# A change to a kernel

A Trainium2 kernel in raw Bass. Each change is traced through the code before it is run; then its result is given, and at the end why.

## The inputs

From the reference program:

~~~python
kernel_name = 'mk_adaln_d1_jaxref_r4_1663d6'
~~~

The reference program's inputs, by name, type and shape:

~~~text
L0_attn_hidden_states: float32 [2, 2048, 512]
L0_attn_in_proj_w: float32 [2048, 512]
L0_attn_conv_w: float32 [1024, 1, 4]
L0_attn_conv_b: float32 [1024]
L0_attn_x_proj_w: float32 [160, 1024]
L0_attn_dt_proj_w: float32 [1024, 128]
L0_attn_dt_proj_b: float32 [1024]
L0_attn_A_log: float32 [1024, 16]
L0_attn_D: float32 [1024]
L0_attn_out_proj_w: float32 [512, 1024]
L0_ffn_factors: float32 [8, 512, 512]
L0_ffn_bias: float32 [512]
L0_c: float32 [2, 512]
L0_wmod: float32 [512, 3072]
~~~

## The kernel

This version passes the check below. Parts that the changes do not touch are left out, as marked.

~~~python
from contextlib import ExitStack
import itertools
import math
import concourse.bass as bass
from concourse import mybir
F32 = mybir.dt.float32
ALU = mybir.AluOpType
ACT = mybir.ActivationFunctionType
P = 128
BATCH, SEQ, DIM = 2, 2048, 512
E, N, TAPS, RANK_DT = 1024, 16, 4, 128
RANK = 8
EPS = 1e-5
ROWS = 256
LB = ROWS // P
CHUNKS = BATCH * SEQ // ROWS
KD = DIM // P
KE = E // P
PAIRS = KE // 2
UNITS = N * PAIRS
STEPS = UNITS // 2
BANKS = 3
# ... lines 23 to 29 stand in the diff
H_LATE = 3
M_AT = (2, 2)
IN_AT = ((2, 3, 4, 5, 7, 8, 9, 10), (1, 3, 4, 5, 8, 9, 10, 11))
TAP_AT = ({5: 0, 7: 1, 10: 2, 12: 3}, {5: 0, 7: 1, 11: 2, 13: 3})
# ... lines 34 to 43 stand in the diff
POOLED = FIRST_POOL + FOLD_POOL + EVERY_POOL * (CHUNKS - 2)
FINAL = CHUNKS - 1
CONV_B, DT_B, SKIP, A_AT = TAPS, TAPS + 1, TAPS + 2, TAPS + 3
CHAN = A_AT + N
SA, CA, SB, CB = range(4)
STAGED = [0, 1, 3, 4, 2, 5]
# ... lines 50 to 52 left out
NORMS = 2 + LB
# ... lines 54 to 56 left out
def wait(eng, sem, value):
    if value > 0:
        eng.wait_ge(sem, value)
# ... lines 60 to 62 left out
    return DVE_TAPS if c else TAPS - 1
def tap_start(c, q):
    return 2 * (PAIRS * c + q) * DVE_TAPS + 2 * (TAPS - 1 - DVE_TAPS) * (PAIRS if c else q)
def quad_of(unit):
    return unit // QUAD, unit % QUAD
def closes_pair(quad):
# ... lines 69 to 81 stand in the diff
def count(flags):
# ... lines 83 to 90 stand in the diff
    c, g = quad // QUADS, quad % QUADS
# ... lines 92 to 97 stand in the diff
    banks = []
    for unit in ALL_UNITS:
        banks.append(unit if unit < BANKS else banks[FREED[unit - BANKS]])
    return banks
def slot_table():
    slots, slot = [], 0
# ... lines 104 to 109 left out
FIRST_SLOT = slot_table()
def slots_of(quad):
    return range(FIRST_SLOT[quad], FIRST_SLOT[quad] + POOLED[quad])
def turned_before(quad):
    before = quad - 1
    while before >= 0 and set(slots_of(quad)).isdisjoint(slots_of(before)):
        before -= 1
    return before + 1
def build(nc, x, win_m, xp_t, dt_t, wo_t, chan, cond_t, wmod, factors, bias, out):
    x_rows = x.rearrange("b (n t p) d -> b n p t d", t=LB, p=P)
    out_rows = out.rearrange("b (n t p) d -> b n p t d", t=LB, p=P)
# ... lines 121 to 124 left out
    bank_of, freed_as = bank_table(), FREED
    ffn_dram = nc.dram_tensor("ffn_scratch", (HALVES, P, 2 * DIM), F32).ap()
    wo_dram = nc.dram_tensor("wo_scratch", (PAIRS, P, 2 * DIM), F32).ap()
    bc_dram = nc.dram_tensor("bc_scratch", (2, 2, N * ROWS), F32).ap()
    with ExitStack() as ctx:
        def sb(name, shape):
            return ctx.enter_context(nc.sbuf_tensor(name, shape, F32))
        def bank(name):
            return ctx.enter_context(nc.psum_tensor(name, [P, 512], F32))
        def sem(name):
            return ctx.enter_context(nc.semaphore(name))
# ... lines 136 to 141 left out
        ident = sb("ident", [P, P])
# ... lines 143 to 150 left out
        small = sb("small", [P, 3, LB])
        bias_in = sb("bias_in", [P, KD])
        bias_col = sb("bias_col", [P, KD, BATCH])
        xa = sb("xa", [P, LB, DIM])
# ... lines 155 to 162 left out
        bc_s = tanh_s[0:2 * N, ROWS:2 * ROWS]
        stat_a = sb("stat_a", [P, LB, 6])
        mv_a = sb("mv_a", [P, LB, 2])
        nrm_a = sb("nrm_a", [P, 2, LB])
        dt = sb("dt", [P, DT_PAIRS, 2, ROWS])
        u = sb("u", [P, U_PAIRS, 2, ROWS])
        b_all = sb("b_all", [P, N, ROWS])
        c_all = sb("c_all", [P, N, ROWS])
# ... lines 171 to 176 stand in the diff
        column = sb("column", [P, N, KE])
        y_rows = sb("y_rows", [P, LB, E])
        xc = sb("xc", [P, LB, DIM])
        yg = sb("yg", [P, KE, ROWS])
        z2 = pre_z[:, 0:LB * DIM].rearrange("p (t d) -> p t d", t=LB)
        stat_c = sb("stat_c", [P, LB, 6])
        mv_c = sb("mv_c", [P, LB, 2])
        nrm_c = sb("nrm_c", [P, 2, LB])
# ... lines 185 to 191 left out
        cond_all = xc[:, :, :].rearrange("p t d -> p (t d)").rearrange("p (k b q) -> p k b q", k=KD, b=BATCH)
        decay = [bank(f"decay{i}") for i in range(BANKS)]
        y_bank = bank("y_bank")
        bank_a = [bank(f"bank_a{i}") for i in range(2)]
        bank_c = [bank(f"bank_c{i}") for i in range(2)]
        ub_made, decay_made, scanned = sem("ub_made"), sem("decay_made"), sem("scanned")
# ... lines 198 to 203 stand in the diff
        a_free = [sem(f"a_free{i}") for i in range(2)]
        c_full = [sem(f"c_full{i}") for i in range(2)]
        c_free = [sem(f"c_free{i}") for i in range(2)]
        xa_loaded, bn_a, stats_a, norm_a, z_a = sem("xa_loaded"), sem("bn_a"), sem("stats_a"), sem("norm_a"), sem("z_a")
        pre_made, tap_done, tapped, diag_made, tanh_h_made, skip_made = sem("pre_made"), sem("tap_done"), sem("tapped"), sem("diag_made"), sem("tanh_h_made"), sem("skip_made")
        pair_read = sem("pair_read")
        dt_made, u_made = sem("dt_made"), sem("u_made")
        h_loaded = [sem(f"h_loaded{i}") for i in range(H_TILES)]
        z_loaded = [sem(f"z_loaded{i}") for i in range(Z_TILES)]
        h_used, z_used = sem("h_used"), sem("z_used")
        bc_stored, h_copied = sem("bc_stored"), sem("h_copied")
        b_loaded = [sem(f"b_loaded{i}") for i in range(2)]
        c_loaded = [sem(f"c_loaded{i}") for i in range(2)]
        fac_added = sem("fac_added")
        ffn_loaded, bias_loaded, ffn_stored = sem("ffn_loaded"), sem("bias_loaded"), sem("ffn_stored")
        wo_scaled, ffn_scaled = sem("wo_scaled"), sem("ffn_scaled")
        wo_kept, wo_stored, ffn_kept, gate_turned = sem("wo_kept"), sem("wo_stored"), sem("ffn_kept"), sem("gate_turned")
        xc_loaded, bn_c, stats_c, norm_c, z_c = sem("xc_loaded"), sem("bn_c"), sem("stats_c"), sem("norm_c"), sem("z_c")
        tanh_g_made, out_stored = sem("tanh_g_made"), sem("out_stored")
        small_loaded, xp_loaded, wo_loaded = sem("small_loaded"), sem("xp_loaded"), sem("wo_loaded")
        stage_loaded = [sem(f"stage_loaded{i}") for i in range(2)]
        stage_used = [sem(f"stage_used{i}") for i in range(2)]
        consts_made, rate_exp, cond_tanh, prep = sem("consts_made"), sem("rate_exp"), sem("cond_tanh"), sem("prep")
        bias_scaled, mods_copied, mods_turned = sem("bias_scaled"), sem("mods_copied"), sem("mods_turned")
        b_spread, b_first, c_first = sem("b_spread"), sem("b_first"), sem("c_first")
        u_first, ub_first = sem("u_first"), sem("ub_first")
        sums_out, norm_l, shift_l, z_l, h2_made = sem("sums_out"), sem("norm_l"), sem("shift_l"), sem("z_l"), sem("h2_made")
        mods_made, rows_abs, rows_sign, rows_made, ident_set = sem("mods_made"), sem("rows_abs"), sem("rows_sign"), sem("rows_made"), sem("ident_set")
        a_jobs, a_frees, c_jobs = A_JOBS[0] * CHUNKS, A_FREES * CHUNKS, C_JOBS * (CHUNKS - 1)
        block = ctx.enter_context(nc.Block())
        def h_lane(c, q):
            return bank_c[q % 2] if c == 0 and q >= 2 else bank_a[q % 2]
        def rows_of(view, c):
            return view[c // PER, c % PER]
        def wait_u(eng, pairs):
            if pairs == 1:
                eng.wait_ge(u_first, 1)
            else:
                wait(eng, u_made, pairs - 1)
# ... lines 243 to 246 left out
        def _(sp):
# ... lines 248 to 251 left out
            def store_bc(c, par):
                sp.wait_ge(a_free[1], A_FREES * c + 4)
                sp.dma_start(bc_dram[par].rearrange("i (n r) -> (i n) r", n=N), bc_s[:, :]).then_inc(bc_stored, 16)
            def load_b(c, par, h):
                if c:
                    sp.wait_ge(ub_made, QUADS * c - 2 * (1 - h) - 1)
                    wait(sp, column_made, SEAM_COLUMNS * seam_count(c - 1))
                sp.wait_ge(bc_stored, 16 * c + 16)
                n0 = h * N // 2
                src = bc_dram[par, 0:1, n0 * ROWS:(n0 + N // 2) * ROWS].to_broadcast([P, N * ROWS // 2])
                sp.dma_start(b_all[:, n0:n0 + N // 2, :].rearrange("p n r -> p (n r)"), src).then_inc(b_loaded[h], 16)
            def load_c(c, par, h):
                if c:
                    sp.wait_ge(multiplied, products_after(UNITS * c - (1 if h else N // 2 + 1)))
                    sp.wait_ge(pooled, QUADS * c - 2 * (1 - h))
                sp.wait_ge(bc_stored, 16 * c + 16)
                n0 = h * N // 2
                src = bc_dram[par, 1:2, n0 * ROWS:(n0 + N // 2) * ROWS].to_broadcast([P, N * ROWS // 2])
                sp.dma_start(c_all[:, n0:n0 + N // 2, :].rearrange("p n r -> p (n r)"), src).then_inc(c_loaded[h], 16)
# ... lines 271 to 310 left out
            def load_quad(dst, i, at, loaded):
                src = bc_dram[0, i:i + 1, at * QUAD * ROWS:(at + 1) * QUAD * ROWS].to_broadcast([P, QUAD * ROWS])
                sp.dma_start(dst[:, at * QUAD:(at + 1) * QUAD, :].rearrange("p n r -> p (n r)"), src).then_inc(loaded, 16)
# ... lines 314 to 332 left out
            def load_xc(c):
# ... lines 334 to 336 left out
                wait(sp, out_stored, 16 * c)
# ... lines 338 to 400 left out
            for t in range(LB):
                sp.wait_ge(c_free[t], c_jobs + 2)
                sp.dma_start(rows_of(out_rows, FINAL)[:, t, :], xc[:, t, :]).then_inc(out_stored, 16)
# ... lines 404 to 406 left out
        def _(pool):
            pool.memset(ident[:, :], 1.0).then_inc(ident_set, 1)
# ... lines 409 to 418 left out
            def deviations(c, mv, nrm, done, normed, used):
                pool.wait_ge(done, c + 1)
                wait(pool, used, c)
# ... lines 422 to 428 left out
            def make_u(c, q):
                pair, k = PAIRS * c + q, slice(2 * q, 2 * q + 2)
                pool.wait_ge(dt_made, pair + 1)
                pool.tensor_tensor(u[:, pair % U_PAIRS, :, :], dt[:, pair % DT_PAIRS, :, :], hc[:, k, :], ALU.mult).then_inc(u_made, 1)
            def carry_seam(c, half):
                es = slice(KE // 2 * half, KE // 2 * (half + 1))
                pool.wait_ge(seam_decay, 2 * seam_count(c) - 1 + half)
                pool.wait_ge(carried, carries_after(UNITS * (c - 1) + N * es.stop // 2 - 1))
# ... lines 437 to 444 left out
            def make_ub(quad):
# ... lines 446 to 453 left out
                wait(pool, scanned, QUAD * (quad - UB_RING + 1))
# ... lines 455 to 458 left out
            def multiply_c(quad):
# ... lines 460 to 466 left out
                pool.wait_ge(scanned, last + 1)
                pool.wait_ge(carried, carries_after(last))
# ... lines 469 to 472 left out
            def add_factor(r):
                pool.wait_ge(ffn_loaded, 16)
                wait(pool, fac_added, 16 * (r - 1))
                pool.dma_start(ffn[:, :, :], fac_v[r], accum_op=ALU.add).then_inc(fac_added, 16)
            def keep_wo(i):
# ... lines 478 to 480 left out
                wait(pool, wo_stored, 16 * i)
# ... lines 482 to 487 left out
            def keep_ffn(i):
# ... lines 489 to 492 left out
                wait(pool, ffn_stored, 16 * i)
# ... lines 494 to 509 left out
            def one_round(c, par, la, lc):
                for g in range(QUADS):
# ... lines 512 to 543 left out
                    if la is not None and g == 12:
                        make_u(c + 1, 0)
                    if la is not None and (c + 1) % PER and g == 13:
# ... lines 547 to 550 left out
            for t in range(LB):
                pool.wait_ge(stats_c, FINAL + 1 + t)
                if t == 0:
                    pool.wait_ge(z_c, FINAL)
# ... lines 555 to 558 left out
        def _(act):
            def keep_carry(unit):
                quad, i = quad_of(unit)
                pair, n = parts(unit)
                q, k = pair % PAIRS, POOLED[quad]
                if on_dve(unit):
# ... lines 565 to 570 stand in the diff
                        return
# ... lines 572 to 577 stand in the diff
                if n == 0:
                    act.wait_ge(marked, pair + 1)
                if unit >= BANKS:
                    before = freed_as[unit - BANKS]
# ... lines 582 to 587 stand in the diff
                                          dt[:, pair % DT_PAIRS, j, :], ACT.Exp, scale=decay_rate[:, e, n:n + 1])
                last.then_inc(decay_made, 1)
            def mark_starts(pair):
                wait_u(act, pair + 1)
                act.activation(dt[:, pair % DT_PAIRS, :, 0], small[:, 2, :], ACT.Copy).then_inc(marked, 1)
            def normalize(c, nrm, src, dst, chain, done):
                act.wait_ge(chain, NORMS * c + NORMS)
                for t in range(LB):
                    last = act.activation(dst[:, t, :], src[:, t, :], ACT.Identity,
                                          bias=nrm[:, 1, t:t + 1], scale=nrm[:, 0, t:t + 1])
                last.then_inc(done, 1)
            def modulate(src, dst, j, b, shift, scale):
                for i in range(2):
                    k = 2 * j + i
                    last = act.activation(dst[:, k, :], src[:, i * ROWS:(i + 1) * ROWS], ACT.Identity,
                                          bias=mods[:, shift, k, b:b + 1], scale=mods[:, scale, k, b:b + 1])
# ... lines 604 to 606 left out
            def modulate_before(c, j):
# ... lines 608 to 611 left out
                modulate(bank_a[j], hT[c % H_RING], j, c // PER, SA, CA).then_inc(a_free[j], 1)
            def copy_h(c, q):
                i, bk = q % 2, h_lane(c, q)
                h = bk[:, :].rearrange("p (j r) -> p j r", j=2)
                pair = slice(2 * q, 2 * q + 2)
# ... lines 617 to 622 left out
                elif c:
                    act.wait_ge(tapped, PAIRS * (c - 1) + q - 1)
                step = 3 * (PAIRS * c + q)
                act.activation(pre[i][:, :, 0:TAPS - 1], hist[c // PER][:, pair, :], ACT.Copy).then_inc(h_copied, 1)
                act.activation(pre[i][:, :, TAPS - 1:], h, ACT.Copy).then_inc(h_copied, 1)
                act.wait_ge(h_copied, step + 1)
                act.activation(hist[c // PER][:, pair, :], h[:, :, ROWS - TAPS + 1:], ACT.Copy).then_inc(h_copied, 1)
                act.wait_ge(h_copied, step + 3)
                for j in range(2):
                    e = 2 * q + j
                    last = act.activation(h[:, j, :], h[:, j, :], ACT.Identity,
                                          bias=conv[:, e, TAPS:TAPS + 1], scale=conv[:, e, TAPS - 1:TAPS])
# ... lines 635 to 645 left out
            def skip(c, q):
                pair = PAIRS * c + q
                act.wait_ge(a_free[q % 2], A_FREES * c + 2 + q // 2)
                wait(act, skip_turned, pair - 1)
                for j in range(2):
                    e = 2 * q + j
                    last = act.activation(skipped[:, q % 2, j, :], hc[:, e, :], ACT.Identity, scale=ch[:, e, SKIP:SKIP + 1])
                last.then_inc(skip_made, 1)
            def copy_y(pair):
# ... lines 655 to 660 stand in the diff
                    act.wait_ge(c_full[q % 2], C_JOBS * (c - 1) + 3 + q // 2)
                elif q == 2:
                    act.wait_ge(wo_scaled, PAIRS)
                act.activation(y_rows[:, :, 2 * q * P:2 * (q + 1) * P], y_bank[:, :].rearrange("p (t e) -> p t e", t=LB),
                               ACT.Copy).then_inc(y_copied, 1)
            def copy_dt(c):
                act.wait_ge(a_full[0], A_JOBS[0] * c + 4)
                act.activation(dtr[:, :], bank_a[0][:, 0:ROWS], ACT.Copy).then_inc(a_free[0], 1)
            def copy_bc(c):
                act.wait_ge(a_full[1], A_JOBS[1] * c + 4)
                wait(act, bc_stored, 16 * c)
                act.activation(bc_s[:, :], bank_a[1][0:2 * N, 0:ROWS], ACT.Copy).then_inc(a_free[1], 1)
            def soft_dt(c, q):
                pair = PAIRS * c + q
                act.wait_ge(a_full[q % 2], A_JOBS[q % 2] * c + 5 + q // 2)
                wait_u(act, pair - DT_PAIRS + 1)
                wait(act, decay_made, N * (pair - DT_PAIRS + 1))
                for j in range(2):
                    e, src = 2 * q + j, bank_a[q % 2][:, j * ROWS:(j + 1) * ROWS]
                    last = act.activation(dt[:, pair % DT_PAIRS, j, :], src, ACT.Softplus, bias=ch[:, e, DT_B:DT_B + 1])
                last.then_inc(dt_made, 1)
            def add_seam(quad):
                c, g = quad // QUADS, quad % QUADS
# ... lines 684 to 686 left out
                act.activation(ub[:, quad % UB_RING, :, :, 0], carry[:, n:n + QUAD, 2 * q:2 * q + 2], ACT.Copy).then_inc(ub_seamed, 1)
            def make_column(c, q, ns=slice(0, N)):
                pair = PAIRS * c + q
                act.wait_ge(u_made, pair)
                if q == 0:
                    act.wait_ge(b_loaded[2 * ns.start // N], 16 * c + 16)
                wait(act, seam_added, SEAM_ADDS * (seam_count(c) - 1))
                for j in range(2):
                    last = act.activation(column[:, ns, 2 * q + j], b_all[:, ns, 0], ACT.Identity,
                                          scale=u[:, pair % U_PAIRS, j, 0:1])
                last.then_inc(column_made, 1)
            def seam_decays(c, half):
                act.wait_ge(dt_made, PAIRS * c + 2 * half + 2)
                wait(act, seam_made, 2 * seam_count(c - 1) - 1 + half if seam_count(c - 1) else 0)
# ... lines 701 to 704 left out
            def tanh_gate(c, q):
# ... lines 706 to 712 left out
                act.activation(tanh_s[:, :], bank_c[q % 2][:, :], ACT.Tanh, scale=0.5).then_inc(tanh_g_made, 1)
            def tanh_gate_last(q):
                act.wait_ge(a_full[q % 2], a_jobs + q // 2 + 1)
                if q == 0:
                    act.wait_ge(bc_stored, 16 * CHUNKS)
                    act.wait_ge(a_full[1], a_jobs)
                    act.wait_ge(c_free[1], C_JOBS * (FINAL - 1) + 2)
                else:
                    act.wait_ge(a_free[(q - 1) % 2], a_frees + (q - 1) // 2 + 1)
                act.activation(tanh_s[:, :], bank_a[q % 2][:, :], ACT.Tanh, scale=0.5).then_inc(tanh_g_made, 1)
# ... lines 723 to 733 left out
            def rows_absolute(i, factor):
                for b in range(BATCH):
                    act.wait_ge(rows_sign, BATCH * i + b + 1)
                    act.activation(bank_c[b][:, :], bank_c[b][:, :], ACT.Abs, scale=2.0 * factor).then_inc(rows_abs, 1)
            act.wait_ge(small_loaded, 32)
            act.activation(decay_rate[:, :, :], ch[:, :, A_AT:], ACT.Exp).then_inc(rate_exp, 1)
            act.activation(cond_s[:, :, :], cond[:, :, :], ACT.Tanh, scale=0.5).then_inc(cond_tanh, 1)
# ... lines 741 to 757 left out
            def one_round(c, par, la, lc):
                for s in range(STEPS):
                    a = s - H_LATE if c == 0 else s
                    step = STEPS * c + s
                    pair = 2 * step // N
# ... lines 763 to 787 left out
                    if c % PER and s == 1:
                        make_column(c, 0, slice(N // 2, N))
# ... lines 790 to 795 left out
                    if lc is not None and s in (1, 3, 5):
# ... lines 797 to 799 left out
                    if la is not None:
# ... lines 801 to 814 left out
                        if s == 28 and (c + 1) % PER:
                            make_column(c + 1, 0, slice(0, N // 2))
                    if c + 2 < CHUNKS and s == 30:
                        z_before(c + 2)
                    if lc is not None:
                        if s == 22:
                            z_after(c - 1)
# ... lines 822 to 827 stand in the diff
                        tanh_gate_last({20: 0, 21: 1, 23: 2, 25: 3}[s])
            rounds(one_round)
            for i in range(UNITS * CHUNKS - BANKS, UNITS * CHUNKS):
                keep_carry(freed_as[i])
            copy_y(PAIRS * CHUNKS - 1)
            for t in range(LB):
                act.wait_ge(shift_l, t + 1)
                act.activation(z2[:, t, :], xc[:, t, :], ACT.Identity,
                               bias=nrm_c[:, 1, t:t + 1], scale=nrm_c[:, 0, t:t + 1]).then_inc(z_l, 1)
            for t in range(LB):
                act.wait_ge(a_full[t], a_jobs + 5)
                for k in range(KD):
                    made = act.activation(hT[(FINAL + 1) % H_RING][:, k, t * P:(t + 1) * P], bank_a[t][:, k * P:(k + 1) * P], ACT.Identity,
                                          bias=mods[:, SB, k, BATCH - 1:BATCH],
                                          scale=mods[:, CB, k, BATCH - 1:BATCH])
                made.then_inc(h2_made, 1)
        @block.tensor
        def _(pe):
            def turn_skip(pair):
                pe.wait_ge(skip_made, pair + 1)
                wait(pe, y_copied, pair)
                for j in range(2):
                    for t in range(LB):
                        at = (2 * t + j) * P
                        last = pe.matmul(y_bank[:, at:at + P], skipped[:, pair % 2, j, t * P:(t + 1) * P], ident[:, :],
                                         start=(j == 0 and t == 0), stop=False, is_transpose=True, skip_group_check=True)
                last.then_inc(skip_turned, 1)
            def turn_state(tile, last_of_pair):
                for j in range(2):
                    for t in range(LB):
                        at = (2 * t + j) * P
                        last = pe.matmul(y_bank[:, at:at + P], tile[:, j, t * P:(t + 1) * P], ident[:, :],
                                         start=False, stop=last_of_pair, is_transpose=True, skip_group_check=True)
                return last
            def turn_on_dve(unit):
                if on_dve(unit):
# ... lines 864 to 869 stand in the diff
                for i in range(k):
                    last = turn_state(state_p[:, slot + i, :, :], False)
                last.then_inc(turned_p, 1)
            def turn_closing(step):
                quad = step // 2
                if step % 2 == 0 and quad >= 2 and not closes_pair(quad - 2):
                    turn_on_pool(quad - 2)
                if step % 2 == 0 and quad and closes_pair(quad - 1):
                    turn_on_pool(quad - 1)
                    turn_on_dve(2 * step - 1)
            def turn_states(step):
                quad = step // 2
                first = quad % (N // QUAD) == 0
                if step % 2 and first:
                    turn_skip(quad // (N // QUAD))
                    turn_on_dve(2 * step - 2)
# ... lines 886 to 896 stand in the diff
                        last = pe.transpose(bank_a[j][:, i * ROWS + t * P:i * ROWS + (t + 1) * P],
                                            xa[:, t, k * P:(k + 1) * P], ident[:, :])
                last.then_inc(a_full[j], 1)
            def project_in(dst, tile, hTc, j):
                for k in range(KD):
                    last = pe.matmul(dst[:, j * ROWS:(j + 1) * ROWS], tile[:, k, :], hTc[:, k, :],
                                     start=(k == 0), stop=(k == KD - 1))
                return last
            def add_tap(c, q):
# ... lines 906 to 908 left out
                for j in range(2):
                    for i, k in enumerate(PE_TAPS):
                        last = pe.matmul(h_lane(c, q)[:, j * ROWS:(j + 1) * ROWS], tap_diag[:, i, 2 * q + j, :],
                                         pre[q % 2][:, j, k:k + ROWS], start=False, stop=(k == TAPS - 2),
                                         skip_group_check=True)
                last.then_inc(tapped, 1)
            def project_h(c, q, j):
                if j == 0 and c == 0 and q >= 2:
                    pe.wait_ge(mods_made, 2)
                elif j == 0:
# ... lines 919 to 923 left out
                for k in range(KD):
                    last = pe.matmul(h_lane(c, q)[:, j * ROWS:(j + 1) * ROWS], win_h[i % H_TILES][:, k, :], hT[c % H_RING][:, k, :],
                                     start=(k == 0 and j == 0), stop=(k == KD - 1), skip_group_check=True)
# ... lines 927 to 947 left out
            def expand_dt(c, q):
                pe.wait_ge(a_free[q % 2], A_FREES * c + 4)
                if q >= 2:
                    pe.wait_ge(dt_made, PAIRS * c + q - 1)
# ... lines 952 to 956 left out
            def project_gate(c, q, j):
                if j == 0:
                    wait(pe, c_free[q % 2], C_JOBS * c + q // 2)
# ... lines 960 to 987 left out
            def turn_z(c, j):
                pe.wait_ge(z_c, c + 1)
                pe.wait_ge(c_free[j], C_JOBS * c + 5)
                for i in range(2):
                    for t in range(LB):
                        k = 2 * j + i
                        last = pe.transpose(bank_c[j][:, i * ROWS + t * P:i * ROWS + (t + 1) * P],
                                            z2[:, t, k * P:(k + 1) * P], ident[:, :])
                last.then_inc(c_full[j], 1)
            def spread_bias(t, b):
                for k in range(KD):
                    pe.matmul(bank_c[t][:, k * P:(k + 1) * P], bias_col[:, k, b:b + 1].to_broadcast([P, P]), ident[:, :],
                              start=(k == 0), stop=False, is_transpose=True, skip_group_check=True)
            def turn_gate():
                pe.wait_ge(rows_made, 2 * BATCH)
                for k in range(KD):
                    for b in range(BATCH):
                        at = k * BATCH + b
                        last = pe.matmul(bank_c[0][:, at:at + 1], gb[0:BATCH, b, k * P:(k + 1) * P], ident[0:BATCH, 0:1],
# ... lines 1007 to 1016 left out
            def project_ffn(c, t, ks):
                for k in ks:
                    last = pe.matmul(bank_c[t][:, :], hT[c % H_RING][:, k, t * P:(t + 1) * P], ffn[:, k, :],
                                     start=False, stop=(k == KD - 1), skip_group_check=True)
                if k == KD - 1:
                    last.then_inc(c_full[t], 1)
            def project_gate_last(q, j):
# ... lines 1024 to 1029 stand in the diff
                pe.wait_ge(z_loaded[i % Z_TILES], 16 * (i // Z_TILES + 1))
                made = project_in(bank_a[q % 2], win_z[i % Z_TILES], hT[FINAL % H_RING], j)
                made.then_inc(a_full[q % 2] if j else z_used, 1)
            def turn_sums_last(q):
                pe.wait_ge(y_copied, PAIRS * FINAL + q + 1)
                pe.wait_ge(a_free[q % 2], a_frees + 2 + q // 2)
                for j in range(2):
                    for t in range(LB):
                        m = 2 * q + j
                        made = pe.transpose(bank_a[q % 2][:, j * ROWS + t * P:j * ROWS + (t + 1) * P],
                                            y_rows[:, t, m * P:(m + 1) * P], ident[:, :])
# ... lines 1041 to 1049 left out
            def turn_z_last(t):
                pe.wait_ge(z_l, t + 1)
                pe.wait_ge(a_free[t], a_frees + 4)
                for k in range(KD):
                    made = pe.transpose(bank_a[t][:, k * P:(k + 1) * P], z2[:, t, k * P:(k + 1) * P], ident[:, :])
                made.then_inc(a_full[t], 1)
            def spread_b(i):
                if i == 0:
                    pe.wait_ge(a_free[1], 4)
                for j in range(2):
                    n = 2 * i + j
                    last = pe.matmul(bank_c[i][:, j * ROWS:(j + 1) * ROWS], ident[0:2 * N, n:n + 1].to_broadcast([2 * N, P]),
# ... lines 1062 to 1117 left out
            def one_round(c, par, la, lc):
                for s in range(STEPS):
# ... lines 1120 to 1173 left out
                    if lc is not None:
# ... lines 1175 to 1178 left out
                    if lc is not None:
                        for q, at in enumerate((9, 10, 11, 12)):
                            if s == at:
                                project_out(c - 1, 0, q)
                        for q, at in enumerate((13, 15, 15, 15)):
                            if s == at:
# ... lines 1185 to 1188 left out
                        if s == 23:
                            ffn_bias(c - 1, 0)
                            project_ffn(c - 1, 0, (0,))
                        if s == 23:
                            project_ffn(c - 1, 0, (1, 2, 3))
                        if s == 26:
# ... lines 1195 to 1200 stand in the diff
                    if la is not None:
                        if 28 <= s <= 31:
                            project_gate(c, (s - 28) // 2, s % 2)
                    else:
                        if s in (17, 18, 20, 22):
                            q = {17: 0, 18: 1, 20: 2, 22: 3}[s]
# ... lines 1207 to 1218 left out
            turn_on_pool(QUADS * CHUNKS - 2)
            turn_on_pool(QUADS * CHUNKS - 1)
            turn_on_dve(UNITS * CHUNKS - 1)
# ... lines 1222 to 1226 left out
            for t in range(LB):
# ... lines 1228 to 1230 left out
            for t in range(LB):
                pe.wait_ge(h2_made, t + 1)
                for k in range(KD):
                    made = pe.matmul(bank_c[t][:, :], hT[(FINAL + 1) % H_RING][:, k, t * P:(t + 1) * P], ffn[:, k, :],
                                     start=False, stop=(k == KD - 1), skip_group_check=True)
                made.then_inc(c_full[t], 1)
        @block.vector
        def _(dve):
            def scan(unit):
                quad, i = quad_of(unit)
                bk = decay[bank_of[unit]]
                dve.wait_ge(decay_made, unit + 1)
                if unit < QUAD:
                    dve.wait_ge(ub_first, unit + 1)
                elif i == 0 and quad // QUADS % PER:
                    dve.wait_ge(ub_seamed, seamed_count(quad))
                elif i == 0:
# ... lines 1248 to 1253 stand in the diff
                    dst = state_p[:, FIRST_SLOT[quad] + i - on_pool(quad)[0], :, :].rearrange("p j r -> p (j r)")
                dve.tensor_tensor_scan(dst, bk[:, :],
                                       ub[:, quad % UB_RING, i, :, :].rearrange("p j r -> p (j r)"),
                                       0.0, ALU.mult, ALU.add).then_inc(scanned, 1)
            def multiply_c(unit):
                if not on_dve(unit):
                    return
                n, i, bk = unit % N, products_after(unit) - 1, decay[bank_of[unit]]
                if unit < QUAD:
                    dve.wait_ge(c_first, 16)
                elif unit % UNITS < N:
                    dve.wait_ge(c_loaded[2 * n // N], 16 * (unit // UNITS) + 16)
                wait(dve, turned_d, i - D_RING + 1)
                dve.wait_ge(scanned, unit + 1)
                dve.tensor_tensor(sc_d[:, i % D_RING, :, :], bk[:, :].rearrange("p (j r) -> p j r", j=2),
                                  c_all[:, n:n + 1, :].to_broadcast([P, 2, ROWS]), ALU.mult).then_inc(multiplied, 1)
            def stats(c, src, stat, bn, used):
                wait(dve, used, c)
                for t in range(LB):
                    last = dve.bn_stats(stat[:, t, :], src[:, t, :])
                last.then_inc(bn, 1)
            def means(c, stat, mv, bn, done, normed):
                dve.wait_ge(bn, c + 1)
                wait(dve, normed, NORMS * c)
                for t in range(LB):
                    last = dve.bn_aggr(mv[:, t, :], stat[:, t, :])
                last.then_inc(done, 1)
            def shifts(c, mv, nrm, normed):
                dve.wait_ge(normed, NORMS * c + 2)
                for t in range(LB):
# ... lines 1284 to 1288 left out
            def taps(c, q):
                bk = h_lane(c, q)
# ... lines 1291 to 1298 left out
            def silu_before(c, q):
                dve.wait_ge(tanh_h_made, PAIRS * c + q + 1)
                wait(dve, skip_made, PAIRS * (c - 1) + q + 1)
# ... lines 1302 to 1312 left out
            def silu_gate_last(q):
                if q == 0:
                    dve.wait_ge(c_full[1], C_JOBS * (FINAL - 1) + 5)
                dve.wait_ge(tanh_g_made, PAIRS * FINAL + q + 1)
# ... lines 1317 to 1319 left out
            def gate_sums_last(q):
                dve.wait_ge(a_full[q % 2], a_jobs + 3 + q // 2)
                part = yg[:, 2 * q:2 * q + 2, :].rearrange("p k r -> p (k r)")
                dve.tensor_tensor(part, bank_a[q % 2][:, :], part, ALU.mult).then_inc(a_free[q % 2], 1)
# ... lines 1324 to 1345 left out
            def copy_mods(i, kind):
                dve.wait_ge(mods_turned, i + 1)
                dst = mods[:, kind, :, :].rearrange("p k b -> p (k b)")
                one = 1.0 if kind in (CA, CB) else 0.0
                dve.tensor_scalar(dst, bank_c[i % 2][:, 0:KD * BATCH], one, None, ALU.add).then_inc(mods_made, 1)
# ... lines 1351 to 1362 left out
            def make_first_u():
                dve.wait_ge(dt_made, 1)
# ... lines 1365 to 1460 left out
            for t in range(LB):
# ... lines 1462 to 1466 left out
                if t == 0:
                    dve.wait_ge(stats_c, FINAL)
                dve.bn_stats(stat_c[:, t, :], xc[:, t, :]).then_inc(bn_c, 1)
                dve.wait_ge(bn_c, FINAL + 1 + t)
                if t == 0:
                    dve.wait_ge(norm_c, NORMS * FINAL)
# ... lines 1473 to 1480 left out
def kernel(**inputs):
# ... lines 1482 to 1487 left out
    at = {k.removeprefix("L0_"): np.asarray(v) for k, v in inputs.items()}
# ... lines 1489 to 1501 left out
~~~

## The check

Each version is built for the chip and then run in the instruction-level simulator with its race detector on. The run must end, and the outputs must be finite and agree with the reference within bounds. A version can fail by a data race, a semaphore race, a deadlock, NaN or inf, wrong values, a read of memory that it has not written, or a refusal by the build. The simulator fills memory that was never written with NaN and refuses most reads of bytes that still belong to an earlier tile.

## Change 1, to the kernel above

~~~diff
--- before.py
+++ after.py
@@ -23,7 +23,7 @@
 QUAD = 4
 QUADS = UNITS // QUAD
 UB_RING = 3
-D_RING = 4
+D_RING = 3
 DVE_TAPS = 1
 PE_TAPS = range(DVE_TAPS, TAPS - 1)
 H_RING = 3
@@ -34,10 +34,13 @@
 ADD_AT = ({6: 0, 8: 1, 11: 2, 13: 3}, {6: 0, 8: 1, 12: 2, 14: 3})
 SILU_AT = ({7: 0, 9: 1, 12: 2, 14: 3}, {8: 0, 10: 1, 14: 2, 16: 3})
 P_RING = 8
+A_RING = 1
+A_AT_UNIT = 0
+A_QUADS = (1, 2, 5, 6, 9, 10, 13, 14)
 U_PAIRS = 3
 H_TILES, Z_TILES = 3, 3
 DT_PAIRS = 5
-EVERY_POOL = (2, 2, 1, 1, 2, 2, 1, 2, 2, 2, 2, 1, 2, 2, 1, 1)
+EVERY_POOL = (2,1,1,1,2,1,1,2,2,1,1,1,2,2,1,1)
 FIRST_POOL = (2, 2, 1, 1, 2, 1, 1, 1, 1, 1, 1, 1, 1, 1, 1, 1)
 FOLD_POOL = (2, 2, 1, 1, 1, 1, 2, 1, 2, 2, 2, 1, 2, 2, 1, 1)
 PER = CHUNKS // BATCH
@@ -69,13 +72,18 @@
     return quad % (N // QUAD) == N // QUAD - 1
 def on_pool(quad):
     return range(POOLED[quad]) if closes_pair(quad) else range(QUAD - POOLED[quad], QUAD)
+def on_act(unit):
+    quad, i = quad_of(unit)
+    return quad >= QUADS and i == A_AT_UNIT and quad % QUADS in A_QUADS
 def on_dve(unit):
     quad, i = quad_of(unit)
-    return i not in on_pool(quad)
+    return i not in on_pool(quad) and not on_act(unit)
 def ends_pool(unit):
     quad, i = quad_of(unit)
     return i == on_pool(quad)[-1]
 def freed_at(unit):
+    if on_act(unit):
+        return (unit | 1) + 0.7
     if not on_dve(unit):
         return unit
     return (unit | 1) + (0.6 if unit % 2 else 0.5)
@@ -83,8 +91,9 @@
     return list(itertools.accumulate(int(flag) for flag in flags))
 ALL_UNITS = range(UNITS * CHUNKS)
 DVE_COUNT = count(on_dve(u) for u in ALL_UNITS)
+ACT_COUNT = count(on_act(u) for u in ALL_UNITS)
 FREED = sorted(ALL_UNITS, key=freed_at)
-CARRIED_COUNT = dict(zip(FREED, count(on_dve(u) or ends_pool(u) for u in FREED)))
+CARRIED_COUNT = dict(zip(FREED, count(on_dve(u) or on_act(u) or ends_pool(u) for u in FREED)))
 def seam_count(c):
     return c - c // PER
 def seamed_count(quad):
@@ -92,6 +101,8 @@
     return QUADS * (seam_count(c) - 1) + g + 1
 def products_after(unit):
     return DVE_COUNT[unit]
+def scaled_after(unit):
+    return ACT_COUNT[unit]
 def carries_after(unit):
     return CARRIED_COUNT[unit]
 def bank_table():
@@ -171,6 +182,8 @@
         ub = sb("ub", [P, UB_RING, QUAD, 2, ROWS])
         state_p = sb("state_p", [P, P_RING, 2, ROWS])
         sc_d = sb("sc_d", [P, D_RING, 2, ROWS])
+        state_a = sb("state_a", [P, A_RING, 2 * ROWS])
+        c_col = sb("c_col", [P, 2, LB, N])
         skipped = sb("skipped", [P, 2, 2, ROWS])
         carry = sb("carry", [P, N, KE])
         seam = sb("seam", [P, N, KE])
@@ -198,6 +211,8 @@
         turned_d, turned_p = sem("turned_d"), sem("turned_p")
         multiplied, pooled, carried = sem("multiplied"), sem("pooled"), sem("carried")
         skip_turned, y_copied = sem("skip_turned"), sem("y_copied")
+        state_turned, scaled_a, summed_a = sem("state_turned"), sem("scaled_a"), sem("summed_a")
+        c_turned, c_col_made = sem("c_turned"), sem("c_col_made")
         ub_seamed, seam_decay, seam_made, marked = sem("ub_seamed"), sem("seam_decay"), sem("seam_made"), sem("marked")
         seam_added, column_made = sem("seam_added"), sem("column_made")
         a_full = [sem(f"a_full{i}") for i in range(2)]
@@ -565,6 +580,10 @@
                     act.wait_ge(multiplied, products_after(unit))
                     src = decay[bank_of[unit]][:, :].rearrange("p (j r) -> p j r", j=2)[:, :, ROWS - 1]
                     dst = carry[:, n, 2 * q:2 * q + 2]
+                elif on_act(unit):
+                    act.wait_ge(scanned, unit + 1)
+                    src = state_a[:, (scaled_after(unit) - 1) % A_RING, :].rearrange("p (j r) -> p j r", j=2)[:, :, ROWS - 1]
+                    dst = carry[:, n, 2 * q:2 * q + 2]
                 else:
                     act.wait_ge(scanned, unit + 1)
                     if not ends_pool(unit):
@@ -572,6 +591,21 @@
                     src = state_p[:, FIRST_SLOT[quad]:FIRST_SLOT[quad] + k, :, ROWS - 1]
                     dst = carry[:, n + 1 - k:n + 1, 2 * q:2 * q + 2]
                 act.activation(dst, src, ACT.Copy).then_inc(carried, 1)
+            def scale_turned(unit):
+                i, n, par = scaled_after(unit), unit % N, unit // UNITS % 2
+                act.wait_ge(state_turned, i)
+                act.wait_ge(carried, carries_after(unit))
+                act.wait_ge(c_col_made, unit // UNITS)
+                for t in range(LB):
+                    cols = slice(2 * t * P, 2 * (t + 1) * P)
+                    last = act.activation(state_a[:, (i - 1) % A_RING, cols], decay[bank_of[unit]][:, cols], ACT.Identity,
+                                          scale=c_col[:, par, t, n:n + 1])
+                last.then_inc(scaled_a, 1)
+            def copy_c_column(c):
+                act.wait_ge(c_turned, c)
+                wait(act, scaled_a, scaled_after(UNITS * (c - 1) - 1))
+                act.activation(c_col[:, c % 2, :, :], bank_a[1][:, 0:LB * 2 * N].rearrange("p (t n) -> p t n", t=LB)[:, :, N:],
+                               ACT.Copy).then_inc(c_col_made, 1)
             def decays(unit):
                 pair, n = parts(unit)
                 bk = decay[bank_of[unit]]
@@ -582,6 +616,9 @@
                     keep_carry(before)
                     if on_dve(before):
                         act.wait_ge(carried, carries_after(before))
+                    if on_act(before):
+                        scale_turned(before)
+                        act.wait_ge(scaled_a, scaled_after(before))
                 for j in range(2):
                     e = 2 * (pair % PAIRS) + j
                     last = act.activation(bk[:, j * ROWS:(j + 1) * ROWS],
@@ -655,6 +692,7 @@
                 c, q = pair // PAIRS, pair % PAIRS
                 act.wait_ge(turned_p, N // QUAD * (pair + 1))
                 act.wait_ge(turned_d, products_after(N * (pair + 1) - 1))
+                wait(act, summed_a, scaled_after(N * (pair + 1) - 1))
                 if pair == 0:
                     act.wait_ge(stage_used[0], len(STAGED) // 2)
                 if c:
@@ -822,6 +860,8 @@
                         if s == 23:
                             act.wait_ge(mods_made, 4)
                             modulate_after(c - 1, 0)
+                    if la is not None and s == 30:
+                        copy_c_column(c + 1)
                     if la is not None and s == 31:
                         tanh_gate(c, 0)
                     if la is None and s in (20, 21, 23, 25):
@@ -864,6 +904,30 @@
                     i = products_after(unit)
                     pe.wait_ge(multiplied, i)
                     turn_state(sc_d[:, (i - 1) % D_RING, :, :], unit % N == N - 1).then_inc(turned_d, 1)
+            def turn_on_act(unit):
+                if on_act(unit):
+                    i, bk = scaled_after(unit), decay[bank_of[unit]]
+                    pe.wait_ge(scanned, unit + 1)
+                    for j in range(2):
+                        for t in range(LB):
+                            at = (2 * t + j) * P
+                            last = pe.matmul(bk[:, at:at + P], state_a[:, (i - 1) % A_RING, j * ROWS + t * P:j * ROWS + (t + 1) * P], ident[:, :],
+                                             start=(j == 0 and t == 0), stop=True, is_transpose=True, skip_group_check=True)
+                    last.then_inc(state_turned, 1)
+            def sum_on_act(unit):
+                if on_act(unit):
+                    i = scaled_after(unit)
+                    pe.wait_ge(scaled_a, i)
+                    for t in range(LB):
+                        cols = slice(2 * t * P, 2 * (t + 1) * P)
+                        last = pe.matmul(y_bank[:, cols], ident[:, :], state_a[:, (i - 1) % A_RING, cols],
+                                         start=False, stop=False, skip_group_check=True)
+                    last.then_inc(summed_a, 1)
+            def turn_c_column(c):
+                pe.wait_ge(dt_made, PAIRS * (c + 1))
+                for t in range(LB):
+                    last = pe.transpose(bank_a[1][:, 2 * t * N:2 * (t + 1) * N], bc_s[:, t * P:(t + 1) * P], ident[0:2 * N, 0:2 * N])
+                last.then_inc(c_turned, 1)
             def turn_on_pool(quad):
                 pe.wait_ge(pooled, quad + 1)
                 k, slot = POOLED[quad], FIRST_SLOT[quad]
@@ -886,11 +950,18 @@
                 if step % 2 or not first:
                     if step:
                         turn_on_dve(2 * step - 1)
+                    turn_on_act(2 * step)
+                    turn_on_act(2 * step + 1)
+                    if step:
+                        sum_on_act(2 * step - 2)
+                        sum_on_act(2 * step - 1)
                     turn_on_dve(2 * step)
             def turn_x(c, j):
                 pe.wait_ge(z_a, c + 1)
                 wait(pe, a_free[j], A_FREES * c)
                 wait(pe, dt_made, PAIRS * c)
+                if j and c >= 2:
+                    pe.wait_ge(c_col_made, c - 1)
                 for i in range(2):
                     for t in range(LB):
                         k = 2 * j + i
@@ -1024,6 +1095,7 @@
                 if j == 0 and q < 2:
                     pe.wait_ge(a_free[q], a_frees)
                     pe.wait_ge(dt_made, PAIRS * CHUNKS)
+                    pe.wait_ge(c_col_made, FINAL)
                 elif j == 0:
                     pe.wait_ge(a_free[q % 2], a_frees + 1)
                 i = KE * FINAL + 2 * q + j
@@ -1195,6 +1267,8 @@
                             project_ffn(c - 1, 1, (1, 2))
                         if s == 27:
                             project_ffn(c - 1, 1, (3,))
+                    if la is not None and s == 30:
+                        turn_c_column(c + 1)
                     if c + 2 < CHUNKS and s == 31:
                         turn_x(c + 2, 0)
                         turn_x(c + 2, 1)
@@ -1248,6 +1322,9 @@
                     dve.wait_ge(ub_made, quad)
                 if on_dve(unit):
                     dst = bk[:, :]
+                elif on_act(unit):
+                    wait(dve, summed_a, scaled_after(unit) - A_RING)
+                    dst = state_a[:, (scaled_after(unit) - 1) % A_RING, :]
                 else:
                     if i == on_pool(quad)[0]:
                         wait(dve, turned_p, turned_before(quad))
~~~

### Trace

1. The hunks in order.
- `D_RING` 4 to 3: depth of `sc_d`.
- `A_RING = 1`, `A_AT_UNIT = 0`, `A_QUADS`, and a new `EVERY_POOL`: which units go to which engine.
- `on_act`, `on_dve`, `freed_at`: a third class of unit, with its own place in `FREED`.
- `ACT_COUNT`, `CARRIED_COUNT`, `scaled_after`: count tables.
- SBUF `state_a` [P, 1, 512] and `c_col` [P, 2, 2, 16]; semaphores `state_turned`, `scaled_a`, `summed_a`, `c_turned`, `c_col_made`.
- ScalarE: an `on_act` branch in `keep_carry`, the new `scale_turned` and `copy_c_column`, calls in `decays`, a wait in `copy_y`, a call at step 30.
- TensorE: `turn_on_act`, `sum_on_act`, `turn_c_column`, their calls, and waits in `turn_x` and `project_gate_last`.
- VectorE: `scan` writes `state_a` for `on_act` units after a wait on `summed_a`.

2. Space. `sc_d` loses one slot of 2·256·4 = 2048 B per partition. `state_a` adds 2048 B and `c_col` adds 2·2·16·4 = 256 B. Net growth is 256 B; the full total cannot be formed because many allocations are left out. PSUM gains no bank.

3. Unit classes. QUADS is 64/4 = 16 and UNITS is 16·4 = 64. CHUNKS is 2·2048/256 = 16. An `on_act` unit is the first unit of quads 1, 2, 5, 6, 9, 10, 13, 14 of every chunk from 1 on, so 8 per chunk. Does one also belong to the pool set? `closes_pair` holds for quads 3 mod 4, which `A_QUADS` avoids. For the others `on_pool` is `range(QUAD - POOLED, QUAD)` with `POOLED` at most 2, so index 0 is never in it. The classes are disjoint. The total of `ACT_COUNT` is 8·15 = 120, and chunk 0 contributes 0.

4. One `on_act` unit, u = 68 (chunk 1, quad 17). `scan` writes `state_a`; PE waits `scanned` ≥ 69, then transposes it back into the unit's own decay bank, whose decays the scan has finished reading. Its four transposes set `start` only on the first. By the Trainium skill's PSUM page, an fp32 transpose with the first-matmul flag clears the bank's bits, and later writes to disjoint columns with clear bits overwrite. The bank therefore holds the transposed state.

5. Does `scale_turned` overwrite `state_a` too early? It waits `state_turned` for PE's reads and `carried` for the carry copy's read of the last column. Those two waits cover both readers. The scale `c_col[:, par, t, n:n + 1]` is a [P, 1] per-partition operand, legal on ScalarE, and the source bank is PSUM, which ScalarE reads. `sum_on_act` waits `scaled_a`, and its layout (2t+j)·P matches `y_bank`. The next `scan` into the slot waits `summed_a` ≥ `scaled_after(unit) - 1`. The ring of one is ordered.

6. Bank turnover. `freed_at(68)` is 69.7 and unit 69 (dve) has 69.6, so `FREED[68] = 69` and `FREED[69] = 68`. `decays(72)` thus carries and scales unit 68. `turn_on_act(68)` comes at PE step 34, two units before the `scan(72)` that waits for unit 68's sum. No cycle appears in the printed calls, although the full loops of PE and VectorE are left out.

7. `D_RING = 3`. `multiply_c` waits `turned_d` ≥ i − 2, and slot i mod 3 was last used by product i − 3, which is exactly what that count covers. The index `(i - 1) % D_RING` on PE agrees. The ring is safe as data; its effect on stalls depends partly on unseen lines.

8. The C column. At step 30 of chunk c, PE runs `turn_c_column(c + 1)` after `dt_made` ≥ 4·(c+2) for argument c+1: its wait is `PAIRS * (c + 1)` with its own c. For argument 1 that is 8, the four pairs of chunk 0 and the four of chunk 1. `soft_dt` of those pairs has then read `bank_a`, so the transposes into `bank_a[1]` come after those reads. `bc_s` has 32 partitions and `ident[0:2 * N, 0:2 * N]` is 32 by 32, so the shapes fit. ScalarE then waits `c_turned` ≥ 1 and issues the copy before its `tanh_gate(c, 0)` at step 31, which rewrites `tanh_s`, where `bc_s` lives; PE's read is covered by the `c_turned` wait.

9. The remaining wait in `copy_c_column(c)` is `wait(act, scaled_a, scaled_after(UNITS * (c - 1) - 1))`. It should protect the `c_col` parity slot from the scaling of chunk c − 2. Values by hand:
- c = 15: unit 64·14 − 1 = 895, the end of chunk 13, count 8·13 = 104. Correct.
- c = 2: unit 63, the end of chunk 0, count 0; `wait` skips it. Correct.
- c = 1: unit 64·0 − 1 = −1.

10. What does `scaled_after(-1)` return? It is `return ACT_COUNT[unit]`, and `count` returns `list(itertools.accumulate(...))`. A Python list indexed by −1 gives its last element, 120. `wait` issues `eng.wait_ge(sem, value)` for any value above 0, so the guard does not drop it: ScalarE gets a wait for `scaled_a` ≥ 120.

11. Is that call made? The call site is `if la is not None and s == 30: copy_c_column(c + 1)` in `one_round`, whose body also handles `c == 0`. The driver `rounds` is left out, but c = 0 has a following chunk, and `turn_x(c + 2, 1)`, from the PE step 31 of chunk 0, waits `c_col_made` ≥ 1, as does `scale_turned` for chunk 1. Without the first column those waits would never clear in sequence, so the design requires the call.

12. Can 120 be reached? `scaled_a` is incremented only by `last.then_inc(scaled_a, 1)` in `scale_turned`, which ScalarE itself issues from `decays` of units in chunk 1 and later. All of those come after this wait on ScalarE's queue, which the PSUM page calls strict FIFO. At step 30 of chunk 0 the semaphore is 0 and stays 0. ScalarE waits for its own future. PE then stops in `turn_x(2, 1)` on `c_col_made` ≥ 1, and VectorE runs out of `decay_made`.

13. Other places before that point. In chunk 0 no unit is `on_act`, so the new state path has not run; `sc_d` is only shallower and its ring is counted correctly. No earlier race or unwritten read appears in the printed lines. The late wait in `project_gate_last` on `c_col_made` ≥ 15 would match the 15 columns.

14. Weighing. The state path closes at its waits. The negative index at c = 1 gives a wait of 120 on a semaphore at 0 that only later ScalarE instructions raise, which holds on every schedule. The forecast is a deadlock at step 30 of chunk 0; a refusal for space is a small residue, with growth of 256 B.

Verdict before the run: it deadlocks (chance of passing: 3 in 100).

### Result

The version deadlocked.

~~~text
DeadlockException: Deadlock detected!
simulate(): machine quiescent with 27 timeline(s) still parked — deadlock:
  core 0 I-1174: parked on SemWait { wait: SyncWait { sync_type: semaphore, id: 107, ant_name: Some("carried"), wait_mode: sem_ge_imm, wait_value: Some(58), wait_reg: None }, receive_overhead_ns: 35 }
  core 0 I-12780: parked on SemWait { wait: SyncWait { sync_type: semaphore, id: 105, ant_name: Some("multiplied"), wait_mode: sem_ge_imm, wait_value: Some(44), wait_reg: None }, receive_overhead_ns: 29 }
  core 0 I-153: parked on SemWait { wait: SyncWait { sync_type: semaphore, id: 126, ant_name: Some("c_full1"), wait_mode: sem_ge_imm, wait_value: Some(1), wait_reg: None }, receive_overhead_ns: 0 }
  core 0 I-22320: parked on SemWait { wait: SyncWait { sync_type: semaphore, id: 101, ant_name: Some("decay_made"), wait_mode: sem_ge_imm, wait_value: Some(63), wait_reg: None }, receive_overhead_ns: 7 }
[cut]
~~~

## Trying a fix

Steps 9 to 12 found it. `decay_made` 63 is `scan(62)`, and `multiplied` 44 and `carried` 58 concern units 62 and 60: all need ScalarE past step 30. Its own line is cut. `scaled_after(-1)` must be 0; other printed calls pass no negative unit.

~~~diff
--- before.py
+++ after.py
@@ -103,5 +103,5 @@
     return DVE_COUNT[unit]
 def scaled_after(unit):
-    return ACT_COUNT[unit]
+    return ACT_COUNT[unit] if unit >= 0 else 0
 def carries_after(unit):
     return CARRIED_COUNT[unit]
~~~

For c = 1 the count becomes 0 and `wait` drops it; nothing has read `c_col` yet, and later chunks keep their counts. TensorE's likely place at unit 62 suggests that `turn_c_column(1)` was already issued. The new state path now runs first in chunk 1. Its waits close in the printed lines, but `sum_on_act` at one step needs `decays` of the next, so a left-out wait between them could still deadlock. Chance of passing: 77 in 100.

The patched version passed the check.

The run confirms that with `scaled_after(-1)` at 0 the round passes step 30 of chunk 0, and that the new state path, feared for a stall between `sum_on_act` and `decays`, ends with right values in the simulator (the patched version was not run on a chip). The patch cures the fault: it drops a wait that protected nothing at c = 1, keeps every later count, and gives up no overlap and no part of the change.

## Why change 1 failed

The rule comes from the code: a Python list indexed by −1 returns its last entry, and `wait` drops only values of 0 or less. Before the change nothing was looked up in `ACT_COUNT`, and the printed lookup of an earlier round's products, in `load_c`, stands behind `if c:`. The Trainium skill's PSUM page calls ScalarE's queue strict FIFO, so a chip would hang too (not run).

The trace in hindsight. The forecast was right. Steps 9, 10 and 12 decided it: argument −1, value 120, and increments that lie only behind the wait.

Step 6 says "two units before the `scan(72)`"; units 68 and 72 are four apart, which is two steps.

Step 12 says "PE then stops in `turn_x(2, 1)`"; the message's `multiplied` wait of 44 belongs to unit 62, so TensorE likely stopped in `turn_on_dve(62)`. That does not touch the cause.

Step 11 rested on the left-out `rounds`; a stall after exactly 62 decays supports the call at step 30. The patched version settles step 6's doubt about a cycle, step 7's about a stall that never ends (in the simulator), and the 256 B residue of step 14.

To carry over. When a change adds a wait whose target is looked up in a count list for an earlier round, compute the index for each round that has no such earlier round: a negative index in Python reads from the end of the list (−1 the final total), and a guard against values of 0 or less does not catch a positive entry.
